# Rework of the key staging in DRAM, the stack loads and the constant fills in the prologue of a fused attention and expert kernel

A Trainium2 kernel in raw Bass, reviewed for correctness before it was run.

## The reference

~~~python
import numpy as np
import jax
import jax.numpy as jnp
def _softmax(x, axis=-1):
    return jax.nn.softmax(x, axis=axis)
def _gelu(x):
    return jax.nn.gelu(x, approximate=True)
def _silu(x):
    return jax.nn.silu(x)
def _sigmoid(x):
    return jax.nn.sigmoid(x)
def _layernorm(x, axis=-1, eps=1e-05):
    m = jnp.mean(x, axis=axis, keepdims=True)
    v = jnp.var(x, axis=axis, keepdims=True)
    return (x - m) / jnp.sqrt(v + eps)
def _scatter_add(tgt, idx, src, axis=0):
    return tgt.at[idx].add(src)
def _segment_sum(src, seg, n):
    return jax.ops.segment_sum(src, seg, n)
kernel_name = 'mk_prb_d1_jaxref_r8_fe87ec'
def setup_inputs(seed: int=0):
    np.random.seed(seed)
    _w = jnp.asarray
    def _L0_attn_setup():
        import jax, jax.numpy as jnp
        import numpy as np
        B, L, D, H, W = (2, 128, 128, 16, 64)
        DH = D // H
        key = jax.random.key(seed)
        ks = jax.random.split(key, 7)
        scale = 0.02
        return {'x': jax.random.normal(ks[0], (B, L, D), dtype=jnp.float32), 'Wq': jax.random.normal(ks[1], (D, D), dtype=jnp.float32) * scale, 'Wk': jax.random.normal(ks[2], (D, D), dtype=jnp.float32) * scale, 'Wv': jax.random.normal(ks[3], (D, D), dtype=jnp.float32) * scale, 'Wo': jax.random.normal(ks[4], (D, D), dtype=jnp.float32) * scale, 'last_k_init': jax.random.normal(ks[5], (W - 1, H, DH), dtype=jnp.float32), 'last_v_init': jax.random.normal(ks[6], (W - 1, H, DH), dtype=jnp.float32)}
    _L0_attn_in = _L0_attn_setup()
    def _L0_ffn_setup():
        import jax, jax.numpy as jnp
        import numpy as np
        E = 32
        H = 128
        I = 64
        G = 8
        TKG = 4
        TOPK = 8
        NSH = 2
        SCALE = 2.5
        key = jax.random.key(seed)
        ks = jax.random.split(key, 10)
        s = 0.02
        return {'hidden_states': jax.random.normal(ks[0], (2, 128, H), jnp.float32), 'gate_w': jax.random.normal(ks[1], (E, H), jnp.float32) * s, 'gate_bias': jax.random.normal(ks[2], (E,), jnp.float32) * s, 'w_gate': jax.random.normal(ks[3], (E, I, H), jnp.float32) * s, 'w_up': jax.random.normal(ks[4], (E, I, H), jnp.float32) * s, 'w_down': jax.random.normal(ks[5], (E, H, I), jnp.float32) * s, 'sh_gate': jax.random.normal(ks[6], (I * NSH, H), jnp.float32) * s, 'sh_up': jax.random.normal(ks[7], (I * NSH, H), jnp.float32) * s, 'sh_down': jax.random.normal(ks[8], (H, I * NSH), jnp.float32) * s}
    _L0_ffn_in = _L0_ffn_setup()
    _d = {'L0_attn_x': _L0_attn_in['x'], 'L0_attn_Wq': _L0_attn_in['Wq'], 'L0_attn_Wk': _L0_attn_in['Wk'], 'L0_attn_Wv': _L0_attn_in['Wv'], 'L0_attn_Wo': _L0_attn_in['Wo'], 'L0_attn_last_k_init': _L0_attn_in['last_k_init'], 'L0_attn_last_v_init': _L0_attn_in['last_v_init'], 'L0_ffn_gate_w': _L0_ffn_in['gate_w'], 'L0_ffn_gate_bias': _L0_ffn_in['gate_bias'], 'L0_ffn_w_gate': _L0_ffn_in['w_gate'], 'L0_ffn_w_up': _L0_ffn_in['w_up'], 'L0_ffn_w_down': _L0_ffn_in['w_down'], 'L0_ffn_sh_gate': _L0_ffn_in['sh_gate'], 'L0_ffn_sh_up': _L0_ffn_in['sh_up'], 'L0_ffn_sh_down': _L0_ffn_in['sh_down']}
    _x0 = _d['L0_attn_x']
    _d['L0_attn_x'] = jax.random.normal(jax.random.fold_in(jax.random.key(seed), 1), (32, 256, 128), dtype=_x0.dtype)
    del _x0
    return _d
def reference(L0_attn_x, L0_attn_Wq, L0_attn_Wk, L0_attn_Wv, L0_attn_Wo, L0_attn_last_k_init, L0_attn_last_v_init, L0_ffn_gate_w, L0_ffn_gate_bias, L0_ffn_w_gate, L0_ffn_w_up, L0_ffn_w_down, L0_ffn_sh_gate, L0_ffn_sh_up, L0_ffn_sh_down):
    def _L0_attn_ref(x, Wq, Wk, Wv, Wo, last_k_init, last_v_init):
        import jax, jax.numpy as jnp
        import numpy as np
        B, L, D, H, W = (2, 128, 128, 16, 64)
        DH = D // H
        b, l, d = x.shape
        w1, h, dh = last_k_init.shape
        w = w1 + 1
        q = (x @ Wq.T).reshape(b, l, h, dh)
        k = (x @ Wk.T).reshape(b, l, h, dh)
        v = (x @ Wv.T).reshape(b, l, h, dh)
        last_k = jnp.broadcast_to(last_k_init[None], (b, w1, h, dh))
        last_v = jnp.broadcast_to(last_v_init[None], (b, w1, h, dh))
        k_pad = jnp.concatenate([last_k, k], axis=1)
        v_pad = jnp.concatenate([last_v, v], axis=1)
        idx = jnp.arange(l)[:, None] + jnp.arange(w)[None, :]
        k_win = k_pad[:, idx]
        v_win = v_pad[:, idx]
        scores = jnp.einsum('blhd,blwhd->blwh', q, k_win) * dh ** (-0.5)
        attn = jax.nn.softmax(scores, axis=2)
        out = jnp.einsum('blwh,blwhd->blhd', attn, v_win).reshape(b, l, d)
        return out @ Wo.T
    def _L0_ffn_ref(hidden_states, gate_w, gate_bias, w_gate, w_up, w_down, sh_gate, sh_up, sh_down):
        import jax, jax.numpy as jnp
        import numpy as np
        E = 32
        H = 128
        I = 64
        G = 8
        TKG = 4
        TOPK = 8
        NSH = 2
        SCALE = 2.5
        B, S, Hd = hidden_states.shape
        h = hidden_states.reshape(-1, Hd)
        logits = h.astype(jnp.float32) @ gate_w.T
        scores = jax.nn.sigmoid(logits)
        sc = scores + gate_bias
        grp = sc.reshape(-1, G, E // G)
        group_scores = jax.lax.top_k(grp, 2)[0].sum(-1)
        gidx = jax.lax.top_k(group_scores, TKG)[1]
        gmask = jnp.sum(jax.nn.one_hot(gidx, G, dtype=sc.dtype), axis=1)
        smask = jnp.repeat(gmask, E // G, axis=1)
        masked = jnp.where(smask > 0, sc, jnp.zeros_like(sc))
        tki = jax.lax.top_k(masked, TOPK)[1]
        tkw = jnp.take_along_axis(scores, tki, axis=1)
        tkw = tkw / (tkw.sum(-1, keepdims=True) + 1e-20)
        tkw = tkw * SCALE
        combine = (jax.nn.one_hot(tki, E, dtype=tkw.dtype) * tkw[..., None]).sum(1)
        g = jax.nn.silu(jnp.einsum('th,eih->tei', h, w_gate))
        u = jnp.einsum('th,eih->tei', h, w_up)
        routed = jnp.einsum('tei,ehi->th', g * u * combine[:, :, None], w_down)
        sg = jax.nn.silu(h @ sh_gate.T)
        shared = sg * (h @ sh_up.T) @ sh_down.T
        return (routed + shared).reshape(B, S, Hd)
    x = L0_attn_x
    xn = _layernorm(x, axis=-1)
    x = x + _L0_attn_ref(xn, L0_attn_Wq, L0_attn_Wk, L0_attn_Wv, L0_attn_Wo, L0_attn_last_k_init, L0_attn_last_v_init) + _L0_ffn_ref(xn, L0_ffn_gate_w, L0_ffn_gate_bias, L0_ffn_w_gate, L0_ffn_w_up, L0_ffn_w_down, L0_ffn_sh_gate, L0_ffn_sh_up, L0_ffn_sh_down)
    return x
_drawn_inputs = setup_inputs
def setup_inputs(seed=0):
    import zlib
    import numpy as np
    out = dict(_drawn_inputs(seed))
    spreads = {}
    factors = {'L0_attn_Wq': 8.0,
     'L0_attn_Wk': 8.0,
     'L0_attn_Wv': 8.0,
     'L0_attn_Wo': 4.646,
     'L0_attn_last_k_init': 8.0,
     'L0_attn_last_v_init': 5.649,
     'L0_ffn_gate_w': 8.0,
     'L0_ffn_gate_bias': 8.0,
     'L0_ffn_w_gate': 8.0,
     'L0_ffn_w_up': 8.0,
     'L0_ffn_w_down': 8.0,
     'L0_ffn_sh_gate': 8.0,
     'L0_ffn_sh_up': 8.0,
     'L0_ffn_sh_down': 8.0}
    for name, (base, spread) in spreads.items():
        noise = np.random.default_rng([zlib.crc32(name.encode()), seed]).standard_normal(out[name].shape)
        drawn = base * np.exp(spread * noise) if base else spread * noise
        out[name] = jnp.asarray(drawn.astype(out[name].dtype))
    for name, factor in factors.items():
        out[name] = (out[name] * factor).astype(out[name].dtype)
    return out
~~~

## The kernel before

This version passed the check below.

Parts that the change does not touch are left out, as marked.

~~~python
from contextlib import ExitStack
import concourse.bass as bass
from concourse import mybir
def attention_and_experts(nc: bass.Bass, x, wq, wk, wv, wo, k_init, v_init, gate_w, gate_bias,
                          w_gate, w_up, w_down, sh_gate, sh_up, sh_down, out):
    f32, f32r, bf16 = mybir.dt.float32, mybir.dt.float32r, mybir.dt.bfloat16
    ALU, ACT, AX = mybir.AluOpType, mybir.ActivationFunctionType, mybir.AxisListType
    P = 128
    NSEQ, L, D = x.shape
    TB = 512
    NBLK = NSEQ * L // TB
    NT = TB // P
    SEQ = TB // L
    WIN = k_init.shape[0] + 1
    H, DH = k_init.shape[1:]
    HG = 4
    NG = H // HG
    NQ = L // WIN
    E, I, _ = w_gate.shape
    TOPK, NGRP, TKG, ROUTE_SCALE = 8, 8, 4, 2.5
    NJ = E * I // P + 1
    SH = NJ - 1
    SCALE = float(DH) ** -0.5
    NEG = -3.0e38
    TAKEN = -3.0e38
    PAIRS = [(0, 3), (3, 5), (5, 6)]
    NR = 6
    M_ROW = NR * DH
    MASK_ROW = 64
    x_t = x.rearrange("(n s) (c p) d -> n p (s c) d", s=SEQ, p=P)
    out_t = out.rearrange("(n s) (c p) d -> n p (s c) d", s=SEQ, p=P)
    ctx = ExitStack()
    with ctx:
        def sb(name, shape, dt=f32):
            return ctx.enter_context(nc.sbuf_tensor(name, shape, dt))
        def sem(name):
            return ctx.enter_context(nc.semaphore(name))
        def dram(name, shape, dt):
            return nc.dram_tensor(name, shape, dt, kind="Internal").ap()
        q_dram = dram("q_dram", [P, NR, TB], bf16)
        k_dram = dram("k_dram", [P, NR, TB], bf16)
        ki_dram = dram("ki_dram", [P, NR, WIN], bf16)
        m_dram = dram("m_dram", [3 * H, TB], bf16)
        zero_dram = dram("zero_dram", [3, H * TB], bf16)
        ident = sb("ident", [P, P])
        identb = sb("identb", [P, P], bf16)
        ones_h = sb("ones_h", [P, HG, 32])
        maskb = sb("maskb", [P, P], bf16)
        sel = sb("sel", [3 * E, SH, P], bf16)
        bias = sb("bias", [P, E])
        half_neg = sb("half_neg", [P, NT])
        whi = sb("whi", [P, 3 * NJ + 2, P], f32r)
        wlo = sb("wlo", [P, 3 * NJ + 2, P], f32r)
        wf = sb("wf", [P, 3, P])
        WQ, WK, GATE = 0, 1, 2
        UP, DOWN = GATE + NJ, GATE + 2 * NJ
        WV, WO, WR = 0, 1, 2
        X = sb("X", [P, NT, P])
        XN = sb("XN", [P, NT, P])
        xnT = sb("xnT", [P, TB])
        xh_f = sb("xh_f", [P, TB], f32r)
        xl_f = sb("xl_f", [P, TB], f32r)
        stats = sb("stats", [P, NT, 6])
        mv = sb("mv", [P, NT, 2])
        veps = sb("veps", [P, NT])
        rstd = sb("rstd", [P, NT])
        QKF = sb("QKF", [P, 2, TB])
        QP = sb("QP", [P, 3, TB], bf16)
        KP = sb("KP", [P, 3, TB], bf16)
        V_STEP = P + DH
        V = sb("V", [P, SEQ * NQ, HG * V_STEP])
        QS = sb("QS", [P, H, TB], bf16)
        KS = sb("KS", [P, 2, H, SEQ, 2 * P], bf16)
        NM = sb("NM", [P, NT, H])
        NMR = sb("NMR", [P, NT, H])
        NMP = sb("NMP", [P, NT, 3, H], bf16)
        MT = sb("MT", [3 * H, TB], bf16)
        ki = sb("ki", [P, WIN])
        kir = sb("kir", [P, WIN])
        kip = sb("kip", [P, 3, WIN], bf16)
        SC = sb("SC", [P, NT, E])
        SB_ = sb("SB_", [P, NT, E])
# ... lines 83 to 87 left out
        GS = sb("GS", [P, NT, NGRP + 4])
        GR = sb("GR", [P, NT, NGRP + 4])
        top = sb("top", [P, NT, 8])
        MS = sb("MS", [P, NT, E])
        MR = sb("MR", [P, NT, E])
        den4 = sb("den4", [P, NT])
        CW = sb("CW", [P, NT, E])
        CP = sb("CP", [P, NT, 3, E], bf16)
        CS = sb("CS", [3 * E, TB], bf16)
        xh = sb("xh", [P, TB], f32r)
        xl = sb("xl", [P, TB], f32r)
        SG = sb("SG", [P, 2, TB])
        HID = sb("HID", [P, 2, TB])
        HH = sb("HH", [P, 4, TB], f32r)
        HL = sb("HL", [P, 4, TB], f32r)
        PT = sb("PT", [P, 4, TB])
        RD = sb("RD", [P, L])
        O = sb("O", [P, TB])
        OT = sb("OT", [P, TB])
        XR = sb("XR", [P, NT, P])
        def bank(name):
            return ctx.enter_context(nc.psum_tensor(name, [P, 512], f32))
        pG, pU, pC, pO, pS, pV = (bank(n) for n in ("pG", "pU", "pC", "pO", "pS", "pV"))
        pF = [bank("pF0"), bank("pF1")]
        stage = KS[:, :, :, :, :].rearrange("p a h s c -> p (a h s c)").bitcast(f32).rearrange("p (j c) -> p j c", c=P)
        J_V = DOWN + NJ
        J_O, J_R, J_KI = J_V + 1, J_V + 2, J_V + 3
        WGROUPS = [(J_V, J_KI), (J_KI, J_KI + 1)] + [(j, min(j + 4, J_V)) for j in range(0, J_V, 4)]
        WBANKS = (pG, pU, pC, pO, pS, pV)
        NWT = len(WGROUPS)
        s_w = sem("small_weights_loaded")
        s_wb = [sem("gate_loaded"), sem("up_loaded"), sem("down_loaded")]
        s_small = sem("small_loaded")
        s_ident = sem("identity_steps")
        s_const = sem("pool_constants")
        s_stage0 = sem("stage_cleared")
        s_wT = sem("weights_transposed")
        s_wh = sem("weights_high_half")
        s_wc = sem("weights_copied")
        s_ki = sem("key_init_split")
        s_kid = sem("key_init_stored")
        s_kis = sem("key_init_stacked")
        s_zero = sem("zero_rows_stored")
        s_clear = sem("query_stack_cleared")
        s_ones = sem("ones_rows_filled")
        s_fill = sem("mask_rows_filled")
        s_vinit = sem("value_init_loaded")
        s_vz = sem("values_zeroed")
        s_xl = sem("x_loaded")
        s_xn = sem("xn_done")
        s_var = sem("variance_done")
        s_rstd = sem("rstd_done")
        s_xT = sem("xT_copied")
        s_xhl = sem("xT_split")
        s_fr = sem("front_bank_ready")
        s_ff = [sem("front_bank0_free"), sem("front_bank1_free")]
        s_qkf = sem("qk_copied")
        s_p2 = sem("qk_parts12_done")
        s_p3 = sem("qk_part3_done")
        s_pst = sem("qk_parts_stored")
        s_stk = [sem("stacks0_loaded"), sem("stacks1_loaded")]
        s_nm = sem("max_parts_done")
        s_mt = sem("max_rows_copied")
# ... lines 151 to 165 left out
        s_dn = sem("down_done")
        s_st = sem("scores_ready")
        s_ex = sem("exp_done")
        s_pv = sem("pv_done")
# ... lines 170 to 174 left out
        s_xr = sem("residual_loaded")
        s_os = sem("out_stored")
        s_dve = sem("dve_chain")
        s_passed, s_passed_pe, s_passed_dve = (sem(f"waits_passed_{e}") for e in ("sp", "pe", "dve"))
        NFU = 24
        NU = SEQ * NQ
        NS = NU * 2
        J_ATT = 6
        LAG = 3
        ROUTER, VALUES, MAXIMA, CROWS, MROWS = 3, 4, 6, 22, 23
        M0 = 8
        NSTK = 4
        NPST = 2 * len(PAIRS)
        def flat(t):
            return t[:, :, :].rearrange("p t e -> p (t e)")
        def up_bank(j):
            return (pU, pV)[j % 2]
        def combine_bank(j):
            return pS if j % 2 and j != J_ATT - 1 else pC
        block = ctx.enter_context(nc.Block())
        @block.sync
        def _(sp):
            def rows(ap):
                return ap.rearrange("(j p) d -> p j d", p=P)
            sp.dma_start(X[:, :, :], x_t[0]).then_inc(s_xl, 16)
# ... lines 200 to 204 left out
            sp.dma_start(stage[0:E, J_R, :], gate_w).then_inc(s_w, 16)
            sp.dma_start(stage[1:WIN, J_KI, :], k_init.rearrange("w h d -> w (h d)")).then_inc(s_w, 16)
            sp.dma_start(stage[:, GATE:GATE + SH, :], rows(w_gate.rearrange("e i h -> (e i) h"))).then_inc(s_wb[0], 16)
            sp.dma_start(stage[:, GATE + SH, :], sh_gate).then_inc(s_wb[0], 16)
            sp.dma_start(stage[:, UP:UP + SH, :], rows(w_up.rearrange("e i h -> (e i) h"))).then_inc(s_wb[1], 16)
            sp.dma_start(stage[:, UP + SH, :], sh_up).then_inc(s_wb[1], 16)
            sp.dma_start(stage[:, DOWN:DOWN + SH, :].rearrange("p j (a i) -> p (j a) i", i=I),
                         w_down.rearrange("e h i -> h e i")).then_inc(s_wb[2], 16)
            sp.dma_start(stage[:, DOWN + SH, :], sh_down).then_inc(s_wb[2], 16)
            sp.dma_start(bias[:, :], gate_bias.rearrange("(a e) -> a e", a=1).broadcast_to([P, E])).then_inc(s_small, 16)
            def pairs(dst, parts, repeated):
                if repeated:
                    return [(dst[:, r0:r1, :], parts[:, a:a + 1, :].broadcast_to([P, r1 - r0, parts.shape[2]]))
                            for a, (r0, r1) in enumerate(PAIRS)]
                return [(dst[:, r0:r1, :], parts[:, 0:r1 - r0, :]) for r0, r1 in PAIRS]
            sp.wait_ge(s_clear, 1)
            sp.dma_start(zero_dram, QS[32:35, :, :]).then_inc(s_zero, 16)
            sp.wait_ge(s_ki, 1)
            for dst, src in pairs(ki_dram, kip, True):
                sp.dma_start(dst, src).then_inc(s_kid, 16)
            def wait(sem, value):
                sp.wait_ge(sem, value)
                if not isinstance(value, int):
                    sp.sem_inc(s_passed, 1)
            def front_parts(m):
                if not isinstance(m, int) or m > 0:
                    for s in range(SEQ):
                        wait(s_stk[s], m * (16 * NSTK))
                for i, (dram_parts, parts) in enumerate(((q_dram, QP), (k_dram, KP))):
                    wait(s_p3, 2 * m + i + 1)
                    wait(s_p2, 2 * m + i + 1)
                    for dst, src in pairs(dram_parts, parts, i == 1):
                        sp.dma_start(dst, src).then_inc(s_pst, 16)
            def stacked(t):
                return t.rearrange("(h d) r t -> (d r) h t", d=DH)
            def front_stacks(m):
                wait(s_pst, 16 * NPST * m + 16 * NPST)
                for s in range(SEQ):
                    if not isinstance(m, int) or m > 0:
                        wait(s_st, NS * m - NS // SEQ * (SEQ - 1 - s))
                    own = slice(s * L, (s + 1) * L)
                    q, k = stacked(q_dram), stacked(k_dram)
                    sp.dma_start(QS[0:M_ROW, :, own], q[:, :, own]).then_inc(s_stk[s], 16)
                    sp.dma_start(KS[0:M_ROW, 1, :, s, :], k[:, :, own]).then_inc(s_stk[s], 16)
                    sp.dma_start(KS[0:M_ROW, 0, :, s, WIN:L], k[:, :, s * L:(s + 1) * L - WIN]).then_inc(s_stk[s], 16)
                    sp.dma_start(QS[M_ROW:M_ROW + 3, :, own],
                                 zero_dram.rearrange("a (h t) -> a h t", h=H)[:, :, own]).then_inc(s_stk[s], 16)
            def max_rows(m):
                wait(s_mt, m + 1)
                sp.dma_start(m_dram, MT[:, :]).then_inc(s_md, 16)
                wait(s_md, 16 * m + 16)
                sp.dma_start(QS[M_ROW:M_ROW + 3, :, :],
                             m_dram.rearrange("(a h) t -> a h t", a=3)).then_inc(s_mr, 16)
            def store(n):
                wait(s_fa, n + 1)
                sp.dma_start(out_t[n], XR[:, :, :]).then_inc(s_os, 16)
            def load_x(m):
                wait(s_xn, m)
                sp.dma_start(X[:, :, :], x_t[m]).then_inc(s_xl, 16)
            def iteration(n, ahead, load):
                max_rows(n)
                if not isinstance(n, int) or n > 0:
                    store(n - 1)
                    wait(s_os, 16 * n)
                sp.dma_start(XR[:, :, :], x_t[n]).then_inc(s_xr, 16)
                if load:
                    load_x(n + 2)
                if ahead:
                    front_parts(n + 1)
                    front_stacks(n + 1)
            load_x(1)
            front_parts(0)
            sp.wait_ge(s_wc, NWT)
            sp.wait_ge(s_ones, 2)
            sp.wait_ge(s_kid, 16 * len(PAIRS))
            sp.wait_ge(s_zero, 16)
            for s in range(SEQ):
                sp.dma_start(KS[0:M_ROW, 0, :, s, 0:WIN], stacked(ki_dram)).then_inc(s_kis, 16)
            front_stacks(0)
            sp.wait_ge(s_vz, 1)
            for s in range(SEQ):
                for i in range(HG):
                    sp.dma_start(V[1:WIN, s * NQ, i * V_STEP:i * V_STEP + P]
                                 .rearrange("p (g y) -> p g y", y=HG * DH)[:, :, 0:DH],
                                 v_init.rearrange("w (g i) d -> i w g d", i=HG)[i]).then_inc(s_vinit, 16)
            iteration(0, True, True)
            with sp.Fori(1, NBLK - 2) as n:
                iteration(n, True, True)
            iteration(NBLK - 2, True, False)
            iteration(NBLK - 1, False, False)
            store(NBLK - 1)
            sp.wait_ge(s_os, 16 * NBLK)
        @block.gpsimd
        def _(pool):
            def front_rstd(m):
                pool.wait_ge(s_var, m + 1)
                pool.tensor_tensor(rstd[:, :], veps[:, :], half_neg[:, :], ALU.pow).then_inc(s_rstd, 1)
            def front_part3(m, i):
                parts = (QP, KP)[i]
                pool.wait_ge(s_p2, 2 * m + i + 1)
                pool.tensor_tensor(parts[:, 2, :], QKF[:, i, :], parts[:, 1, :], ALU.subtract).then_inc(s_p3, 1)
            pool.memset(half_neg[:, :], -0.5).then_inc(s_const, 1)
            pool.memset(ident[:, :], 0.0).then_inc(s_ident, 1)
            pool.wait_ge(s_ident, 1)
            pool.affine_select(out=ident[:, :], in_=ident[:, :], compare_op=ALU.not_equal, fill=1.0,
                               base=0, pattern=[[-1, P]], channel_multiplier=1).then_inc(s_ident, 1)
            pool.wait_ge(s_const, 1)
            front_rstd(0)
            pool.memset(maskb[:, :], 0.0).then_inc(s_const, 1)
            pool.memset(sel[:, :, :], 0.0).then_inc(s_const, 1)
            pool.memset(ones_h[:, :, :], 0.0).then_inc(s_const, 1)
            pool.wait_ge(s_const, 4)
            pool.affine_select(out=maskb[:, :], in_=maskb[:, :], compare_op=ALU.is_ge, fill=NEG,
                               base=WIN - 1, pattern=[[1, P]], channel_multiplier=-1).then_inc(s_const, 1)
            pool.wait_ge(s_const, 5)
            pool.affine_select(out=maskb[:, :], in_=maskb[:, :], compare_op=ALU.is_ge, fill=NEG,
                               base=0, pattern=[[-1, P]], channel_multiplier=1).then_inc(s_const, 1)
            pool.wait_ge(s_const, 6)
            pool.memset(maskb[32:MASK_ROW, :], 1.0).then_inc(s_const, 1)
            pool.wait_ge(s_const, 7)
            front_part3(0, 0)
            front_part3(0, 1)
            for a in range(3):
                pool.wait_ge(s_const, 7 + a)
                part = sel[:, :, :].rearrange("p j (b i) -> p j b i", b=2)
                pool.affine_select(out=part, in_=part, compare_op=ALU.not_equal, fill=1.0, base=-E * a,
                                   pattern=[[-2, SH], [-1, 2], [0, I]], channel_multiplier=1).then_inc(s_const, 1)
            for i in range(HG):
                pool.memset(ones_h[:, i, i * DH:(i + 1) * DH], 1.0).then_inc(s_const, 1)
            pool.memset(V[:, :, :], 0.0).then_inc(s_vz, 1)
            def low(n, j):
                pool.wait_ge(s_hh, NJ * n + j + 1)
                pool.tensor_tensor(HL[:, j % 4, :], HID[:, j % 2, :], HH[:, j % 4, :].bitcast(f32),
                                   ALU.subtract).then_inc(s_hl, 1)
            def iteration(n, ahead):
                for j in range(NJ):
                    if ahead and j == 1:
                        front_rstd(n + 1)
                    low(n, j)
                    if ahead and j in (5, 6):
                        front_part3(n + 1, j - 5)
            iteration(0, True)
            with pool.Fori(1, NBLK - 1) as n:
                iteration(n, True)
            iteration(NBLK - 1, False)
        @block.tensor
        def _(pe):
            def split3(dst, w, hi, lo):
                nc.tensor.matmul(dst, whi[:, w, :], hi, start=True, stop=False)
                nc.tensor.matmul(dst, whi[:, w, :], lo, start=False, stop=False)
                return nc.tensor.matmul(dst, wlo[:, w, :], hi, start=False, stop=True)
            def use(m, u):
                pe.wait_ge(s_ff[u % 2], m * (NFU // 2) + u // 2)
                return pF[u % 2]
            def front_x(m):
                b = use(m, 0)
                pe.wait_ge(s_xn, m + 1)
                for t in range(NT):
                    last = nc.tensor.transpose(b[:, t * P:(t + 1) * P], XN[:, t, :], ident[:, :])
                last.then_inc(s_fr, 1)
            def front_qk(m):
                pe.wait_ge(s_xhl, m + 1)
                for i, w in enumerate((WQ, WK)):
                    b = use(m, 1 + i)
                    split3(b[:, :], w, xh_f[:, :], xl_f[:, :]).then_inc(s_fr, 1)
# ... lines 370 to 384 left out
            def front_scores(m, k):
# ... lines 386 to 388 left out
                if k % (NT * NG // SEQ) == 0:
                    pe.wait_ge(s_stk[s], (m + 1) * (16 * NSTK))
                for i in range(HG):
                    h = hg * HG + i
# ... lines 393 to 415 left out
            def gate(n, j):
                if j == 0:
                    pe.wait_ge(s_xb, 2 * (n + 1))
                if j == J_ATT + 1:
                    pe.wait_ge(s_ex, NS * (n + 1))
                pe.wait_ge(s_sg, NJ * n + j)
                split3(pG[:, :], GATE + j, xh[:, :], xl[:, :]).then_inc(s_gr, 1)
            def up(n, j):
                if j in (J_ATT + 1, J_ATT + 2):
                    pe.wait_ge(s_on, SEQ * n + j - J_ATT)
                pe.wait_ge(s_h1, NJ * n + max(j - 1, 0))
                split3(up_bank(j)[:, :], UP + j, xh[:, :], xl[:, :]).then_inc(s_ur, 1)
                if j < SH:
                    if j == 0:
                        pe.wait_ge(s_cs, n + 1)
                    pe.wait_ge(s_hid, NJ * n + (j if j in (J_ATT - 1, J_ATT) else max(j - 1, 0)))
                    nc.tensor.matmul(combine_bank(j)[:, :], sel[:, j, :], CS[:, :],
                                     start=True, stop=True).then_inc(s_cr, 1)
            def down(n, j):
                if j == 0:
# ... lines 436 to 442 left out
            def scores(n, k):
# ... lines 444 to 451 left out
                else:
                    pe.wait_ge(s_ex, NS * n + k - 1)
                q0 = s * L + w * WIN
                for i in range(8):
                    h = half * 8 + i
                    last = nc.tensor.matmul((pS, pG)[half][:, i * WIN:(i + 1) * WIN],
                                            KS[:, w % 2, h, s, (w // 2) * P:(w // 2 + 1) * P],
                                            QS[:, h, q0:q0 + WIN], start=True, stop=True)
                last.then_inc(s_st, 1)
            def weigh(n, u):
                s, w = divmod(u, NQ)
                if w == 0:
                    pe.wait_ge(s_h1, NJ * n + J_ATT + s)
                pe.wait_ge(s_ex, NS * n + 2 * u + 2)
                b = up_bank(J_ATT + 1 - s)
                for c in range(2):
# ... lines 468 to 477 left out
            def project_out(n):
                pe.wait_ge(s_on, SEQ * (n + 1))
                nc.tensor.matmul(pO[:, :], wf[:, WO, :], O[:, :], start=False, stop=False).then_inc(s_or, 1)
            def finish(n):
                pe.wait_ge(s_oc, n + 1)
# ... lines 483 to 487 left out
            def iteration(n, ahead):
                m = n + 1
                for j in range(NJ):
# ... lines 491 to 512 left out
                    if j == J_ATT:
# ... lines 514 to 517 left out
                        if ahead:
                            for s in range(SEQ):
                                front_v(m, s)
                        for u in range(NU):
# ... lines 522 to 530 left out
            pe.wait_ge(s_w, 16 * 6)
            for k, (j0, j1) in enumerate(WGROUPS):
                if k == len(WBANKS):
                    pe.wait_ge(s_wc, 3)
                    front_qk(0)
                    front_router(0)
                if k >= len(WBANKS):
                    pe.wait_ge(s_wc, k + 1 - len(WBANKS))
                if k >= 2:
                    for a in range(3):
                        if j1 > GATE + a * NJ:
                            pe.wait_ge(s_wb[a], 32)
                for j in range(j0, j1):
                    last = nc.tensor.transpose(WBANKS[k % len(WBANKS)][:, (j - j0) * P:(j - j0 + 1) * P],
                                               stage[:, j, :], ident[:, :])
                last.then_inc(s_wT, 1)
            pe.wait_ge(s_wc, NWT)
            for s in range(SEQ):
                front_v(0, s)
            pe.wait_ge(s_const, 14)
            pe.wait_ge(s_fill, 3)
            pe.wait_ge(s_kis, 16 * SEQ)
            pe.wait_ge(s_vinit, 16 * HG * SEQ)
            for k in range(NT * NG):
                front_scores(0, k)
            front_combine(0)
            iteration(0, True)
            with pe.Fori(1, NBLK - 1) as n:
                iteration(n, True)
            iteration(NBLK - 1, False)
            down(NBLK - 1, SH - 1)
            down(NBLK - 1, SH)
            finish(NBLK - 1)
        @block.scalar
        def _(act):
            copy = ACT.Copy
            def copied(u):
                return s_ff[u % 2]
            def front_x(m):
                act.wait_ge(s_fr, NFU * m + 1)
                nc.scalar.activation(xnT[:, :], pF[0][:, :], copy).then_inc(s_xT, 1)
                act.wait_ge(s_xT, m + 1)
                act.sem_inc(copied(0), 1)
            def front_qk(m):
                for i in range(2):
                    act.wait_ge(s_fr, NFU * m + 2 + i)
                    act.wait_ge(s_p3, 2 * m)
                    nc.scalar.activation(QKF[:, i, :], pF[(1 + i) % 2][:, :], copy,
                                         scale=SCALE if i == 0 else 1.0).then_inc(s_qkf, 1)
                    act.wait_ge(s_qkf, 2 * m + i + 1)
                    act.sem_inc(copied(1 + i), 1)
            def front_v(m):
                act.wait_ge(s_pv, NU * m)
                for s in range(SEQ):
                    act.wait_ge(s_fr, NFU * m + VALUES + s + 1)
                    b = pF[(VALUES + s) % 2]
                    for w in range(NQ):
                        rows = slice(0, P) if w else slice(WIN, P)
                        diag = (V[rows, s * NQ + w, :].rearrange("p (i x) -> p i x", x=V_STEP)[:, :, 0:P]
                                .rearrange("p i (g y) -> p i g y", y=HG * DH)[:, :, :, 0:DH])
# ... lines 591 to 596 left out
            def front_combine(m):
                act.wait_ge(s_fr, NFU * m + CROWS + 1)
                act.wait_ge(s_cr, SH * m)
                nc.scalar.activation(CS[:, :], pF[CROWS % 2][0:3 * E, :].bitcast(bf16)[:, 0:TB], copy).then_inc(s_cs, 1)
                act.wait_ge(s_cs, m + 1)
                act.sem_inc(copied(CROWS), 1)
            def front_max(m):
                act.wait_ge(s_fr, NFU * m + MROWS + 1)
                act.wait_ge(s_md, 16 * m)
                nc.scalar.activation(MT[:, :], pF[MROWS % 2][0:3 * H, :].bitcast(bf16)[:, 0:TB], copy).then_inc(s_mt, 1)
                act.wait_ge(s_mt, m + 1)
                act.sem_inc(copied(MROWS), 1)
            def out_copy(n):
                act.wait_ge(s_dn, NJ * (n + 1))
                act.wait_ge(s_fT, n)
                nc.scalar.activation(OT[:, :], pO[:, :], copy).then_inc(s_oc, 1)
            def hand_over(m):
                act.wait_ge(s_ur, NJ * m)
                act.wait_ge(s_xhl, m + 1)
                nc.scalar.activation(xh[:, :], xh_f[:, :].bitcast(f32), copy).then_inc(s_xb, 1)
            def gate(n, j):
                act.wait_ge(s_gr, NJ * n + j + 1)
                act.wait_ge(s_h1, NJ * n + max(j - 1, 0))
                nc.scalar.activation(SG[:, j % 2, :], pG[:, :], ACT.Silu).then_inc(s_sg, 1)
            def high(n, j):
                act.wait_ge(s_hid, NJ * n + j + 1)
                act.wait_ge(s_dn, NJ * n + max(j - 3, 0))
                nc.scalar.activation(HH[:, j % 4, :], HID[:, j % 2, :], copy).then_inc(s_hh, 1)
            def exps(n, k):
                act.wait_ge(s_st, NS * n + k + 1)
                act.wait_ge(s_pv, NU * n + max(k // 2 - 1, 0))
                nc.scalar.activation(PT[:, k % 4, :], (pS, pG)[k % 2][:, :], ACT.Exp).then_inc(s_ex, 1)
            def iteration(n, ahead):
                m = n + 1
                for j in range(NJ):
# ... lines 632 to 645 left out
                    if j == J_ATT:
                        if ahead:
                            front_router(m)
                        for k in range(NS):
                            exps(n, k)
                            if k == 1:
# ... lines 652 to 657 left out
            front_x(0)
            for k, (j0, j1) in enumerate(WGROUPS):
                whole = WBANKS[k % len(WBANKS)]
                act.wait_ge(s_wT, k + 1)
                if k == 0:
                    nc.scalar.activation(wf[:, :, :].rearrange("p j c -> p (j c)"), whole[:, 0:3 * P],
                                         copy).then_inc(s_wc, 1)
                elif k == 1:
                    act.wait_ge(s_wc, 1)
                    nc.scalar.activation(ki[:, :], whole[:, 0:WIN], copy).then_inc(s_wc, 1)
                else:
                    nc.scalar.activation(whi[:, j0:j1, :].rearrange("p j c -> p (j c)"), whole[:, 0:(j1 - j0) * P],
                                         copy).then_inc(s_wh, 1)
                if k == len(WBANKS) - 1:
                    front_qk(0)
                    front_router(0)
            act.wait_ge(s_vz, 1)
            front_v(0)
            hand_over(0)
            front_combine(0)
            iteration(0, True)
            with act.Fori(1, NBLK - 1) as n:
                iteration(n, True)
            iteration(NBLK - 1, False)
            out_copy(NBLK - 1)
        @block.vector
        def _(dve):
            v = nc.vector
            chain = {"base": 0, "k": 0}
# ... lines 687 to 705 left out
            def front_norm(m):
                dve.wait_ge(s_rstd, m + 1)
                if not isinstance(m, int) or m > 0:
                    dve.wait_ge(s_fr, NFU * (m - 1) + 1)
                for t in range(NT):
# ... lines 711 to 717 left out
            def front_qk(m, i):
                parts = (QP, KP)[i]
                dve.wait_ge(s_qkf, 2 * m + i + 1)
                dve.wait_ge(s_pst, 16 * NPST * m)
                link(v.tensor_copy(parts[:, 0, :], QKF[:, i, :]))
                link(v.tensor_tensor(QKF[:, i, :], QKF[:, i, :], parts[:, 0, :], ALU.subtract))
                v.tensor_copy(parts[:, 1, :], QKF[:, i, :]).then_inc(s_p2, 1)
            def front_logits(m):
                dve.wait_ge(s_fr, NFU * m + ROUTER + 1)
# ... lines 727 to 778 left out
            def front_max(m, k):
                t, hg = divmod(k, NG)
                dve.wait_ge(s_fr, NFU * m + MAXIMA + k + 1)
                v.tensor_reduce(NM[:, t, hg * HG:(hg + 1) * HG],
                                pF[(MAXIMA + k) % 2][:, :].rearrange("p (h r) -> p h r", h=HG),
                                AX.X, ALU.max, negate=True).then_inc(s_ff[(MAXIMA + k) % 2], 1)
                if k == NT * NG - 1:
                    dve.wait_ge(s_ff[0], (NFU // 2) * m + 11)
# ... lines 787 to 809 left out
            def normalise(n, s):
                dve.wait_ge(s_pv, NU * n + NQ * (s + 1))
                dve.wait_ge(s_or, n)
                if s > 0:
                    dve.wait_ge(s_on, SEQ * n + s)
                b = up_bank(J_ATT + 1 - s)
                link(v.reciprocal(RD[:, :], b[:, L:2 * L]))
# ... lines 817 to 822 left out
            def iteration(n, ahead):
                m = n + 1
                for j in range(NJ):
# ... lines 826 to 831 left out
                    if ahead and 0 <= k < NT * NG:
                        front_max(m, k)
                    if j == 5 and (not isinstance(n, int) or n > 0):
                        finish(n - 1)
                    if j < SH:
# ... lines 837 to 854 left out
                    if j == J_ATT:
                        normalise(n, 0)
                        if ahead:
                            front_route_c(m)
                        normalise(n, 1)
                if ahead:
                    front_max_parts(m)
            v.memset(stage[:, J_R:J_KI + 1, :], 0.0).then_inc(s_stage0, 1)
            front_stats(0)
            front_variance(0)
            v.memset(GS[:, :, NGRP:NGRP + 4], 3.0e38)
            dve.wait_ge(s_ident, 2)
            link(v.tensor_copy(identb[:, :], ident[:, :]))
            front_norm(0)
            v.memset(QS[32:MASK_ROW, :, :], 0.0).then_inc(s_clear, 1)
            front_split(0)
            dve.wait_ge(s_wc, 2)
            link(v.tensor_copy(kip[:, 0, :], ki[:, :]))
            link(v.tensor_tensor(kir[:, :], ki[:, :], kip[:, 0, :], ALU.subtract))
            link(v.tensor_copy(kip[:, 1, :], kir[:, :]))
            v.tensor_tensor(kip[:, 2, :], kir[:, :], kip[:, 1, :], ALU.subtract).then_inc(s_ki, 1)
            for k in range(2, NWT):
                j0, j1 = WGROUPS[k]
                dve.wait_ge(s_wh, k - 1)
                v.tensor_tensor(wlo[:, j0:j1, :].rearrange("p j c -> p (j c)"),
                                WBANKS[k % len(WBANKS)][:, 0:(j1 - j0) * P],
                                whi[:, j0:j1, :].rearrange("p j c -> p (j c)").bitcast(f32),
                                ALU.subtract).then_inc(s_wc, 1)
                if k == len(WBANKS) - 1:
                    front_qk(0, 0)
                    front_qk(0, 1)
                    front_logits(0)
            dve.wait_ge(s_wc, NWT)
            dve.wait_ge(s_const, 7)
            rows = maskb[32:MASK_ROW, :].rearrange("p (a r) -> p a r", a=1)
            for a in range(2):
                v.tensor_copy(KS[32:MASK_ROW, a, :, :, :].rearrange("p h s (c r) -> p (h s c) r", r=P),
                              rows.broadcast_to([32, H * SEQ * 2, P])).then_inc(s_ones, 1)
            rows = maskb[MASK_ROW:P, :].rearrange("p (a r) -> p a r", a=1)
            for a in range(2):
                v.tensor_copy(KS[MASK_ROW:P, a, :, :, :].rearrange("p h s (c r) -> p (h s c) r", r=P),
                              rows.broadcast_to([P - MASK_ROW, H * SEQ * 2, P])).then_inc(s_fill, 1)
            v.tensor_copy(QS[MASK_ROW:P, :, :].rearrange("p h (c q) -> p (h c) q", q=WIN),
                          identb[MASK_ROW:P, MASK_ROW:P].rearrange("p (a q) -> p a q", a=1)
                          .broadcast_to([WIN, H * NT * 2, WIN])).then_inc(s_fill, 1)
            dve.wait_ge(s_small, 16)
            front_route_a(0)
            front_route_b(0)
            front_route_c(0)
            hand_over(0)
            for k in range(NT * NG):
                front_max(0, k)
            front_max_parts(0)
            before = chain["k"]
            LINKS = 34
            iteration(0, True)
            assert chain["k"] == before + LINKS, chain
            with dve.Fori(1, NBLK - 1) as n:
                chain["base"], chain["k"] = n * LINKS + before, 0
                iteration(n, True)
                assert chain["k"] == LINKS, chain
            chain["base"], chain["k"] = before + LINKS * (NBLK - 1), 0
            iteration(NBLK - 1, False)
            finish(NBLK - 1)
_INS = ["L0_attn_x", "L0_attn_Wq", "L0_attn_Wk", "L0_attn_Wv", "L0_attn_Wo", "L0_attn_last_k_init",
        "L0_attn_last_v_init", "L0_ffn_gate_w", "L0_ffn_gate_bias", "L0_ffn_w_gate", "L0_ffn_w_up",
        "L0_ffn_w_down", "L0_ffn_sh_gate", "L0_ffn_sh_up", "L0_ffn_sh_down"]
def kernel(**inputs):
# ... lines 923 to 925 left out
    from concourse.bass_utils import run_bass_kernel_spmd as _run
    nc = _bacc.Bacc("TRN2", target_bir_lowering=False, num_devices=1)
    arrays, args = {}, []
    for name in _INS:
        a = _np.ascontiguousarray(inputs[name])
        arrays[name + "_dram"] = a
        args.append(nc.dram_tensor(name + "_dram", a.shape, _mybir.dt.from_np(a.dtype), kind="ExternalInput").ap())
    shape = inputs["L0_attn_x"].shape
    args.append(nc.dram_tensor("out_dram", shape, _mybir.dt.float32, kind="ExternalOutput").ap())
# ... lines 935 to 938 left out
~~~

## The change

Each sequence gets its own DRAM tensor that holds the 64 initial key columns followed by its 256 keys. Both shifted key stacks then become one plain load each, at column offsets 0 and `WIN`, and the separate load of the initial keys disappears. The prologue loads the query stacks as soon as the query and key parts are stored, without waiting for the weight transposes that still occupy `KS`. The constant rows of `QS` are filled early from the bf16 identity, one mask half of `KS` moves to the scalar engine, and the clearing of `V` comes earlier on the pool engine.

~~~diff
--- before.py
+++ after.py
@@ -37,10 +37,9 @@
             return ctx.enter_context(nc.semaphore(name))
         def dram(name, shape, dt):
             return nc.dram_tensor(name, shape, dt, kind="Internal").ap()
         q_dram = dram("q_dram", [P, NR, TB], bf16)
-        k_dram = dram("k_dram", [P, NR, TB], bf16)
-        ki_dram = dram("ki_dram", [P, NR, WIN], bf16)
+        k_dram = [dram(f"k{s}_dram", [P, NR, WIN + L], bf16) for s in range(SEQ)]
         m_dram = dram("m_dram", [3 * H, TB], bf16)
         zero_dram = dram("zero_dram", [3, H * TB], bf16)
         ident = sb("ident", [P, P])
         identb = sb("identb", [P, P], bf16)
@@ -125,13 +124,13 @@
         s_wh = sem("weights_high_half")
         s_wc = sem("weights_copied")
         s_ki = sem("key_init_split")
         s_kid = sem("key_init_stored")
-        s_kis = sem("key_init_stacked")
         s_zero = sem("zero_rows_stored")
         s_clear = sem("query_stack_cleared")
         s_ones = sem("ones_rows_filled")
         s_fill = sem("mask_rows_filled")
+        s_identb = sem("identity_bf16_done")
         s_vinit = sem("value_init_loaded")
         s_vz = sem("values_zeroed")
         s_xl = sem("x_loaded")
         s_xn = sem("xn_done")
@@ -183,9 +182,9 @@
         LAG = 3
         ROUTER, VALUES, MAXIMA, CROWS, MROWS = 3, 4, 6, 22, 23
         M0 = 8
         NSTK = 4
-        NPST = 2 * len(PAIRS)
+        NPST = len(PAIRS) * (1 + SEQ)
         def flat(t):
             return t[:, :, :].rearrange("p t e -> p (t e)")
         def up_bank(j):
             return (pU, pV)[j % 2]
@@ -219,37 +218,45 @@
                 return [(dst[:, r0:r1, :], parts[:, 0:r1 - r0, :]) for r0, r1 in PAIRS]
             sp.wait_ge(s_clear, 1)
             sp.dma_start(zero_dram, QS[32:35, :, :]).then_inc(s_zero, 16)
             sp.wait_ge(s_ki, 1)
-            for dst, src in pairs(ki_dram, kip, True):
-                sp.dma_start(dst, src).then_inc(s_kid, 16)
+            for s in range(SEQ):
+                for dst, src in pairs(k_dram[s][:, :, 0:WIN], kip, True):
+                    sp.dma_start(dst, src).then_inc(s_kid, 16)
             def wait(sem, value):
                 sp.wait_ge(sem, value)
                 if not isinstance(value, int):
                     sp.sem_inc(s_passed, 1)
             def front_parts(m):
                 if not isinstance(m, int) or m > 0:
                     for s in range(SEQ):
                         wait(s_stk[s], m * (16 * NSTK))
-                for i, (dram_parts, parts) in enumerate(((q_dram, QP), (k_dram, KP))):
-                    wait(s_p3, 2 * m + i + 1)
-                    wait(s_p2, 2 * m + i + 1)
-                    for dst, src in pairs(dram_parts, parts, i == 1):
+                wait(s_p3, 2 * m + 1)
+                wait(s_p2, 2 * m + 1)
+                for dst, src in pairs(q_dram, QP, False):
+                    sp.dma_start(dst, src).then_inc(s_pst, 16)
+                wait(s_p3, 2 * m + 2)
+                wait(s_p2, 2 * m + 2)
+                for s in range(SEQ):
+                    for dst, src in pairs(k_dram[s][:, :, WIN:WIN + L], KP[:, :, s * L:(s + 1) * L], True):
                         sp.dma_start(dst, src).then_inc(s_pst, 16)
             def stacked(t):
                 return t.rearrange("(h d) r t -> (d r) h t", d=DH)
+            def query_stack(s):
+                own = slice(s * L, (s + 1) * L)
+                sp.dma_start(QS[0:M_ROW, :, own], stacked(q_dram)[:, :, own]).then_inc(s_stk[s], 16)
+                sp.dma_start(QS[M_ROW:M_ROW + 3, :, own],
+                             zero_dram.rearrange("a (h t) -> a h t", h=H)[:, :, own]).then_inc(s_stk[s], 16)
+            def key_stacks(s):
+                for a in range(2):
+                    sp.dma_start(KS[0:M_ROW, a, :, s, :],
+                                 stacked(k_dram[s])[:, :, a * WIN:a * WIN + L]).then_inc(s_stk[s], 16)
             def front_stacks(m):
                 wait(s_pst, 16 * NPST * m + 16 * NPST)
                 for s in range(SEQ):
-                    if not isinstance(m, int) or m > 0:
-                        wait(s_st, NS * m - NS // SEQ * (SEQ - 1 - s))
-                    own = slice(s * L, (s + 1) * L)
-                    q, k = stacked(q_dram), stacked(k_dram)
-                    sp.dma_start(QS[0:M_ROW, :, own], q[:, :, own]).then_inc(s_stk[s], 16)
-                    sp.dma_start(KS[0:M_ROW, 1, :, s, :], k[:, :, own]).then_inc(s_stk[s], 16)
-                    sp.dma_start(KS[0:M_ROW, 0, :, s, WIN:L], k[:, :, s * L:(s + 1) * L - WIN]).then_inc(s_stk[s], 16)
-                    sp.dma_start(QS[M_ROW:M_ROW + 3, :, own],
-                                 zero_dram.rearrange("a (h t) -> a h t", h=H)[:, :, own]).then_inc(s_stk[s], 16)
+                    wait(s_st, NS * m - NS // SEQ * (SEQ - 1 - s))
+                    query_stack(s)
+                    key_stacks(s)
             def max_rows(m):
                 wait(s_mt, m + 1)
                 sp.dma_start(m_dram, MT[:, :]).then_inc(s_md, 16)
                 wait(s_md, 16 * m + 16)
@@ -273,15 +280,17 @@
                     front_parts(n + 1)
                     front_stacks(n + 1)
             load_x(1)
             front_parts(0)
+            sp.wait_ge(s_pst, 16 * NPST)
+            sp.wait_ge(s_zero, 16)
+            for s in range(SEQ):
+                query_stack(s)
             sp.wait_ge(s_wc, NWT)
             sp.wait_ge(s_ones, 2)
-            sp.wait_ge(s_kid, 16 * len(PAIRS))
-            sp.wait_ge(s_zero, 16)
+            sp.wait_ge(s_kid, 16 * len(PAIRS) * SEQ)
             for s in range(SEQ):
-                sp.dma_start(KS[0:M_ROW, 0, :, s, 0:WIN], stacked(ki_dram)).then_inc(s_kis, 16)
-            front_stacks(0)
+                key_stacks(s)
             sp.wait_ge(s_vz, 1)
             for s in range(SEQ):
                 for i in range(HG):
                     sp.dma_start(V[1:WIN, s * NQ, i * V_STEP:i * V_STEP + P]
@@ -323,16 +332,16 @@
             pool.memset(maskb[32:MASK_ROW, :], 1.0).then_inc(s_const, 1)
             pool.wait_ge(s_const, 7)
             front_part3(0, 0)
             front_part3(0, 1)
+            pool.memset(V[:, :, :], 0.0).then_inc(s_vz, 1)
             for a in range(3):
                 pool.wait_ge(s_const, 7 + a)
                 part = sel[:, :, :].rearrange("p j (b i) -> p j b i", b=2)
                 pool.affine_select(out=part, in_=part, compare_op=ALU.not_equal, fill=1.0, base=-E * a,
                                    pattern=[[-2, SH], [-1, 2], [0, I]], channel_multiplier=1).then_inc(s_const, 1)
             for i in range(HG):
                 pool.memset(ones_h[:, i, i * DH:(i + 1) * DH], 1.0).then_inc(s_const, 1)
-            pool.memset(V[:, :, :], 0.0).then_inc(s_vz, 1)
             def low(n, j):
                 pool.wait_ge(s_hh, NJ * n + j + 1)
                 pool.tensor_tensor(HL[:, j % 4, :], HID[:, j % 2, :], HH[:, j % 4, :].bitcast(f32),
                                    ALU.subtract).then_inc(s_hl, 1)
@@ -548,9 +557,8 @@
             for s in range(SEQ):
                 front_v(0, s)
             pe.wait_ge(s_const, 14)
             pe.wait_ge(s_fill, 3)
-            pe.wait_ge(s_kis, 16 * SEQ)
             pe.wait_ge(s_vinit, 16 * HG * SEQ)
             for k in range(NT * NG):
                 front_scores(0, k)
             front_combine(0)
@@ -670,8 +678,13 @@
                                          copy).then_inc(s_wh, 1)
                 if k == len(WBANKS) - 1:
                     front_qk(0)
                     front_router(0)
+            act.wait_ge(s_const, 6)
+            act.wait_ge(s_wc, NWT)
+            nc.scalar.activation(KS[MASK_ROW:P, 1, :, :, :].rearrange("p h s (c r) -> p (h s c) r", r=P),
+                                 maskb[MASK_ROW:P, :].rearrange("p (a r) -> p a r", a=1)
+                                 .broadcast_to([P - MASK_ROW, H * SEQ * 2, P]), copy).then_inc(s_fill, 1)
             act.wait_ge(s_vz, 1)
             front_v(0)
             hand_over(0)
             front_combine(0)
@@ -863,11 +876,16 @@
             front_stats(0)
             front_variance(0)
             v.memset(GS[:, :, NGRP:NGRP + 4], 3.0e38)
             dve.wait_ge(s_ident, 2)
-            link(v.tensor_copy(identb[:, :], ident[:, :]))
+            v.tensor_copy(identb[:, :], ident[:, :]).then_inc(s_identb, 1)
             front_norm(0)
-            v.memset(QS[32:MASK_ROW, :, :], 0.0).then_inc(s_clear, 1)
+            dve.wait_ge(s_identb, 1)
+            for r0, then in ((32, s_clear), (MASK_ROW, s_fill)):
+                r1 = MASK_ROW if r0 == 32 else P
+                v.tensor_copy(QS[r0:r1, :, :].rearrange("p h (c q) -> p (h c) q", q=WIN),
+                              identb[r0:r1, MASK_ROW:P].rearrange("p (a q) -> p a q", a=1)
+                              .broadcast_to([r1 - r0, H * NT * 2, WIN])).then_inc(then, 1)
             front_split(0)
             dve.wait_ge(s_wc, 2)
             link(v.tensor_copy(kip[:, 0, :], ki[:, :]))
             link(v.tensor_tensor(kir[:, :], ki[:, :], kip[:, 0, :], ALU.subtract))
@@ -889,15 +907,11 @@
             rows = maskb[32:MASK_ROW, :].rearrange("p (a r) -> p a r", a=1)
             for a in range(2):
                 v.tensor_copy(KS[32:MASK_ROW, a, :, :, :].rearrange("p h s (c r) -> p (h s c) r", r=P),
                               rows.broadcast_to([32, H * SEQ * 2, P])).then_inc(s_ones, 1)
-            rows = maskb[MASK_ROW:P, :].rearrange("p (a r) -> p a r", a=1)
-            for a in range(2):
-                v.tensor_copy(KS[MASK_ROW:P, a, :, :, :].rearrange("p h s (c r) -> p (h s c) r", r=P),
-                              rows.broadcast_to([P - MASK_ROW, H * SEQ * 2, P])).then_inc(s_fill, 1)
-            v.tensor_copy(QS[MASK_ROW:P, :, :].rearrange("p h (c q) -> p (h c) q", q=WIN),
-                          identb[MASK_ROW:P, MASK_ROW:P].rearrange("p (a q) -> p a q", a=1)
-                          .broadcast_to([WIN, H * NT * 2, WIN])).then_inc(s_fill, 1)
+            v.tensor_copy(KS[MASK_ROW:P, 0, :, :, :].rearrange("p h s (c r) -> p (h s c) r", r=P),
+                          maskb[MASK_ROW:P, :].rearrange("p (a r) -> p a r", a=1)
+                          .broadcast_to([P - MASK_ROW, H * SEQ * 2, P])).then_inc(s_fill, 1)
             dve.wait_ge(s_small, 16)
             front_route_a(0)
             front_route_b(0)
             front_route_c(0)
~~~

## The check

The check is the build for the chip, then a run in the instruction-level simulator with its race detector on. The run must end, and the outputs must be finite and agree with the reference within bounds. The ways it can end:

A. it passes
B. a data race: two accesses to the same memory (SBUF, PSUM or DRAM) that nothing orders, a PSUM bank conflict among them
C. a semaphore race: a wait that different increments can meet, or an increment or clear that is not ordered with a wait and can change what the wait sees
D. deadlock or hang: instructions wait on each other for ever, whether the build finds the cycle, the simulator stops, or the run times out
E. NaN or inf turns up in an output or on the way
F. wrong values: finite, but they differ from the reference by more than the check allows
G. a read of memory that was never written or still holds another tile's data, or an access out of bounds
H. the build refuses the kernel: no space, an operand or instruction that the hardware rules do not allow, or a check of the builder such as low-precision accumulation
I. the chip stops the program with an error

## The review, before the run

With the given shapes SEQ = 2, WIN = 64, L = 256, NBLK = 16, NU = 8, NS = 16 and NWT = 16.

**Key layout.** `k_dram[s]` is [128, 6, 320]. The initial keys go to columns 0:64 and the block's keys to 64:320, and `PAIRS` covers rows 0..5, so every byte is written before a read. `key_stacks` reads 0:256 for a=0 and 64:320 for a=1, which matches the old contents of `KS`. In `stacked`, d steps 6·320 and r steps 320, so `(d r)` still merges into 48 rows.

**DRAM order.** `sp.wait_ge(s_kid, 16 * len(PAIRS) * SEQ)` is 96 for six stores. Stores of initial keys and of block keys are unordered with each other but touch disjoint columns. Later rewrites wait in `front_parts` for `s_stk[s]` at 64·m, so all earlier stack loads have finished reading.

**Counts.**
- `NPST` is 9: three query stores and six key stores. SP and DVE both use the symbol, at 144 per block.
- Each `s_stk[s]` gets two DMAs from `query_stack` and two from `key_stacks`, which is 64 and equals 16·`NSTK`. PE waits only for the full multiple, so the early query loads cannot release it.
- `s_fill` gets one increment from the DVE `QS` copy, one from ACT and one from the DVE `KS` copy. The only visible wait is for 3, so all three are needed whatever their order.
- `s_clear` remains 1 and `s_ones` remains 2.

**Early write of QS.** `QS` does not share memory with `stage`; only `KS` does. The query load overwrites rows 32:48, which DVE filled (`s_clear` waited) and from which `zero_dram` was read (`s_zero` waited before `query_stack`). The DVE fill of rows 64:128 is on other partitions.

**QS contents.** `identb[32:64, 64:128]` lies off the diagonal and is all zero, so it replaces the memset exactly. Rows 64:128 get the 64×64 identity as before. DVE waits on `s_identb` before it reads `identb`. PE's use of `identb` in the combine step follows `s_fill` 3.

**KS fill on ACT.** It waits for `s_wc` at NWT, by which point PE has finished every transpose from `stage`. `s_const` 6 is the second `affine_select` on `maskb`; the seventh step writes rows 32:64 only, and ACT reads 64:128. ACT writes a=1 and DVE a=0, while DMA takes rows 0:48 after `s_ones`. Shapes agree at [64, 64, 128], partitions start at 64, and -3.0e38 stays finite in bf16.

**The first 64 key columns in the loop.** They are now rewritten every block. The wait on `s_st` at 16·m − 8·(1−s) covers every `scores` read of that sequence. Dropping PE's wait on `s_kis` is sound, because the same bytes now count in `s_stk`. Dropping the m>0 guard in `front_stacks` is safe, because it is called only with n + 1.

**Deadlock.** The new ACT wait needs DVE to finish `wlo`. Of ACT, that needs only its earlier instructions, including `front_qk(0)` and `front_router(0)` at k = 5. PE then waits for `s_fill` 3, and ACT's contribution does not depend on later PE work. SP's wait for all of `s_pst` needs only its own stores. The earlier `V` memset still precedes both users of `s_vz`.

**DVE chain.** One `link` left the prologue, but `before = chain["k"]` is computed and the 34 links per iteration are unchanged. The wait on `s_identb` also follows the unsignalled `GS` memset, as the old link did. `front_norm(0)` has its own wait on `s_rstd`.

**Build and numerics.** The semaphore count is unchanged and no SBUF is added. DMA patterns have three dimensions. The bf16 splits and all arithmetic are the same.

The least trusted place is the hand-over of `KS` from weight staging to three writers (ACT, DVE and DMA). Their partition and plane ranges are disjoint where unordered, and each waits for NWT.

Chances: A 0.92, B 0.03, C 0.01, D 0.01, E 0.005, F 0.01, G 0.005, H 0.01, I 0.
Forecast: A

## The result

The version passed the check.

## Which parts matter

Each of these was run through the same check:

- the change without its part at lines 674 to 899 (from `act.wait_ge(s_vz, 1)`) of the kernel before: passed the check

## Why

The version passed, so the check found no race, no stall and no output outside its bounds. The reasons below come from reading the printed lines. The slips described were not run.

**Key tensors in DRAM.** Columns 0:64 of each `k_dram[s]` are written once, by the `kip` stores on `s_kid`. Columns 64:320 are rewritten each block. `key_stacks` reads `a * WIN:a * WIN + L`, so plane 0 gets the initial keys and then keys 0..191, and plane 1 gets keys 0..255. The old loads gave the same layout. `sp.wait_ge(s_kid, 16 * len(PAIRS) * SEQ)` is 96 for six stores. With the old value of 48, this wait alone would not have shown all six stored.

**Counts of the stores.** `NPST = len(PAIRS) * (1 + SEQ)` is 9, and each block issues three query stores and six key stores. At the old value of 6, SP's wait would have been for 96 of 144. The stack loads could then have started while key parts were still on their way.

**Counts of the stack loads.** Two DMAs in `query_stack` and two in `key_stacks` bring `s_stk[s]` to 64 per block, which is 16·`NSTK`. PE waits for `(m + 1) * (16 * NSTK)`, so the early query loads, worth 32, cannot release it. The initial-key bytes now arrive in a load counted here, which is why the wait on `s_kis` could go.

**Early writes to `QS`.** `query_stack` writes rows 0:48 and 48:51. DVE has filled rows 32:64 under `s_clear`, and the store to `zero_dram` reads rows 32:35. SP waits for `s_clear` before that store, and for `sp.wait_ge(s_zero, 16)` before the loads. The latter orders the query load after the reading of rows 32:35, and the loading of the zero rows after their store.

**The first 64 columns of plane 0.** They are now rewritten in each block, under the wait `NS * m - NS // SEQ * (SEQ - 1 - s)`. For m = 1 that is 8 for the first sequence and 16 for the second, out of 16 `scores` groups per block. The old loads of the remaining columns used the same wait.

**`KS` after weight staging.** `stage` is a view of `KS`, so filling it too early would destroy weights. ACT waits for `s_wc` at `NWT` = 16: two increments of its own and fourteen from DVE. DVE's subtraction for a group follows PE's transposes of that group through `s_wh` and `s_wT`. ACT then fills rows 64:128 of plane 1, DVE fills rows 64:128 of plane 0 and rows 32:64 of both planes, and the DMAs write rows 0:48 after `s_ones`. `act.wait_ge(s_const, 6)` covers both `affine_select` steps on `maskb`; the seventh step touches rows 32:64 only.

**`s_fill`.** It gets three increments, and PE's wait is for 3, so their order does not matter.

**What the other run decides.** With the ACT and DVE hunks taken out, the version also passed. The new DRAM layout, the early query loads, the earlier clearing of `V` and the dropped `s_kis` therefore hold with the old memset and fills too. They do not depend on the new fills.

**What is not settled.** The remaining parts were not run one at a time, and no single wait was removed. No run shows which of the new waits are strictly needed. No times are shown.

## On a chip

No run on a chip is shown. The skill page on VectorE says that the drain between two Vector instructions does not make a same-engine read-after-write safe, and `dve.wait_ge(s_identb, 1)` is the printed wait that orders the `QS` fills after the write of `identb`. The instructions of `front_norm(0)` stand between them as well, and part of that body is left out. The DRAM hand-over rests on the full semaphore counts in the code, which the DMA skill page names as the sign that data has landed.

## The review in hindsight

The forecast was right. The deciding steps were the counts with real numbers (nine stores behind `NPST`, 64 per `s_stk[s]`, three increments of `s_fill`) and the check that `s_wc` at `NWT` orders every transpose from `stage` before the three writers of `KS`. The run without the ACT and DVE hunks shows that the other changes also pass without the new fills, a question the review did not take up.

There are two small flaws. On `QS` the review names only the overlap at rows 32:48. The second DMA of `query_stack` also writes rows 48:51, which lie in the range that DVE filled; the same waits cover it. The remark that PE's use of `identb` in the combine step follows `s_fill` 3 agrees with the printed order, since `front_combine(0)` comes after that wait, but the PE lines that use `identb` are left out, so the printed lines cannot show that there is no earlier use.

## What to carry to other kernels

When loads are split, merged or moved earlier, recount every increment per block against every symbolic total, as with `NPST` and `NSTK` here, and check that no partial count can meet a wait. When a semaphore is dropped, find the wait that now covers the same bytes. When fills of a buffer that doubles as staging space move to another engine, list each writer's partitions and planes, and find the wait that follows the last staging read. As the DMA skill page states, only the full increment shows that a transfer has landed.
